# A change to a kernel

A Trainium2 kernel in Tile for eight cores. Each change is traced through the code before it is run; then its result is given, and at the end why.

## The inputs

From the reference program:

~~~python
kernel_name = 'mk_flamingo_gated_d1_seqx_r2_4d1db9'
~~~

The reference program's inputs, by name, type and shape, before any split over the cores:

~~~text
x: bfloat16 [8, 512, 512]
ctx_1024: bfloat16 [8, 512, 512]
g_xattn: bfloat16 [1]
g_ffn: bfloat16 [1]
L0_xattn_Wq: bfloat16 [512, 512]
L0_xattn_bq: bfloat16 [512]
L0_xattn_Wk: bfloat16 [512, 512]
L0_xattn_bk: bfloat16 [512]
L0_xattn_Wv: bfloat16 [512, 512]
L0_xattn_bv: bfloat16 [512]
L0_xattn_Wo: bfloat16 [512, 512]
L0_xattn_bo: bfloat16 [512]
L0_ffn_Wr: bfloat16 [512, 8]
L0_ffn_br: bfloat16 [8]
L0_ffn_W1: bfloat16 [8, 512, 2048]
L0_ffn_b1: bfloat16 [8, 2048]
L0_ffn_W2: bfloat16 [8, 2048, 512]
L0_ffn_b2: bfloat16 [8, 512]
~~~

## The kernel

This version passes the check below.

~~~python
import math
import numpy as np
import ml_dtypes
import concourse.bass as bass
from concourse import mybir
from concourse.masks import make_identity
from concourse.libnrt import ArmIdentity, PhysicalAddress, get_dma_mask_from_physical
F32 = mybir.dt.float32
BF = mybir.dt.bfloat16
U32 = mybir.dt.uint32
I32 = mybir.dt.int32
ACT = mybir.ActivationFunctionType
ALU = mybir.AluOpType
AX = mybir.AxisListType
GROUPS = [list(range(8))]
ARMS = 512
CAP = 615
SLOTS = 640
NKEY = 32
KBITS = (5, 10, 15, 20, 24)
ROUNDS = len(KBITS)
BIG = 1.0e6
SAFE = 60.0 * 60.0 * 32.0
def input_shard_spec():
    s = ("core_a", "core_b", "hbm")
    return {
        "x": (s, None, None),
        "ctx_1024": (s, None, None),
        "L0_ffn_W1": (s, None, None),
        "L0_ffn_b1": (s, None),
        "L0_ffn_W2": (s, None, None),
        "L0_ffn_b2": (s, None),
    }
def _const_table():
    cols = {}
    parts = []
    at = 0
    def add(name, a):
        nonlocal at
        a = np.asarray(a, np.float32)
        if a.ndim == 1:
            a = np.broadcast_to(a[None, :], (128, a.shape[0]))
        parts.append(a)
        cols[name] = (at, at + a.shape[1])
        at += a.shape[1]
    p = np.arange(128)
    add("iota", np.arange(SLOTS))
    add("tri", (p[:, None] < p[None, :]))
    b, t = np.meshgrid(np.arange(8), np.arange(4), indexing="ij")
    add("frow", (t * 1024 + b * 128).reshape(-1))
    add("pcol", p[:, None])
    add("kp1", np.arange(1, NKEY + 1))
    add("slot1", (np.arange(5)[None, :] * 128 + p[:, None] + 1))
    add("eoff", np.arange(8) * SLOTS)
    add("iota8", np.arange(8))
    add("blk", (p[:, None] // 32 == np.arange(32)[None, :]))
    return np.ascontiguousarray(np.concatenate(parts, 1)), cols
def kernel(tc, ins, outs):
    nc = tc.nc
    V, S, G, T = nc.vector, nc.scalar, nc.gpsimd, nc.tensor
    out = outs[0]
    ctab, ccol = _const_table()
    ctab_d = nc.inline_tensor(ctab, name="ctab")
    keys = np.arange(1, NKEY + 1)[None, :, None] * (2.0 ** -np.asarray(KBITS, np.float64))[:, None, None]
    thr_d = nc.inline_tensor(np.broadcast_to(keys, (ROUNDS, NKEY, 32)).reshape(1, -1).astype(ml_dtypes.bfloat16), name="keys")
    import contextlib
    with contextlib.ExitStack() as es:
        sb = es.enter_context(tc.sbuf_pool(name="sb", bufs=1))
        wk = es.enter_context(tc.sbuf_pool(name="wk", bufs=3))
        dr = es.enter_context(tc.tile_pool(name="dr", bufs=1, space=bass.MemoryType.DRAM))
        pa_cm = tc.sbuf_pool(name="pa", bufs=1)
        pa = pa_cm.__enter__()
        pa_cm2 = tc.sbuf_pool(name="wkP", bufs=12)
        wkP = pa_cm2.__enter__()
        psS = es.enter_context(tc.psum_pool(name="psS", bufs=2))
        psO = es.enter_context(tc.psum_pool(name="psO", bufs=2))
        psG = es.enter_context(tc.psum_pool(name="psG", bufs=2))
        pid = nc.sync.partition_id()
        es.enter_context(tc.manual_schedule())
        x_sb = pa.tile([128, 4, 512], BF, name="x_sb")
        xv = ins["x"][0].rearrange("(t p) d -> p t d", p=128)
        wT = {nm: pa.tile([128, 4, 512], BF, name="T_" + nm) for nm in ("Wk", "ctx", "Wq", "Wv", "Wo")}
        src = {"Wk": ins["L0_xattn_Wk"][:, :], "ctx": ins["ctx_1024"][0], "Wq": ins["L0_xattn_Wq"][:, :],
               "Wv": ins["L0_xattn_Wv"][:, :], "Wo": ins["L0_xattn_Wo"][:, :]}
        def load_T(nm, lo=0, hi=512):
            nc.sync.dma_start_transpose(out=wT[nm][:, :, lo:hi], in_=src[nm][lo:hi, :])
        brow = sb.tile([24, 128], BF, name="brow")
        g2 = sb.tile([128, 2], BF, name="g2")
        bv_b = pa.tile([128, 512], BF, name="bv_b")
        bo_b = pa.tile([128, 512], BF, name="bo_b")
        br_b = sb.tile([128, 8], BF, name="br_b")
        wr = sb.tile([128, 4, 8], BF, name="wr")
        b2r = sb.tile([128, 512], BF, name="b2r")
        wsink2 = sb.tile([128, 8], F32, name="wsink2")
        ct = sb.tile([128, ctab.shape[1]], F32, name="ct")
        w1 = sb.tile([128, 4, 2048], BF, name="w1")
        w2 = sb.tile([128, 16, 512], BF, name="w2")
        nc.sync.dma_start(out=x_sb[:, 0:2], in_=xv[:, 0:2])
        nc.scalar.dma_start(out=brow[0:4, :], in_=ins["L0_xattn_bq"][:].rearrange("(c p) -> c p", p=128))
        nc.scalar.dma_start(out=brow[4:8, :], in_=ins["L0_xattn_bk"][:].rearrange("(c p) -> c p", p=128))
        nc.scalar.dma_start(out=brow[8:24, :], in_=ins["L0_ffn_b1"][0].rearrange("(c p) -> c p", p=128))
        load_T("ctx")
        done = {}
        for w in ("Wk", "Wq", "Wk", "Wq"):
            lo_w = done.get(w, 0)
            load_T(w, lo_w, lo_w + 128)
            done[w] = lo_w + 128
        load_T("Wv")
        load_T("Wk", 256)
        load_T("Wq", 256)
        nc.sync.dma_start(out=bv_b[:], in_=ins["L0_xattn_bv"][:].unsqueeze(0).to_broadcast([128, 512]))
        nc.sync.dma_start(out=x_sb[:, 2:4], in_=xv[:, 2:4])
        load_T("Wo")
        nc.sync.dma_start(out=g2[:, 0:1], in_=ins["g_xattn"][:].unsqueeze(0).to_broadcast([128, 1]))
        nc.sync.dma_start(out=g2[:, 1:2], in_=ins["g_ffn"][:].unsqueeze(0).to_broadcast([128, 1]))
        nc.sync.dma_start(out=bo_b[:], in_=ins["L0_xattn_bo"][:].unsqueeze(0).to_broadcast([128, 512]))
        nc.sync.dma_start(out=ct[:], in_=ctab_d[:, :])
        nc.sync.dma_start(out=br_b[:], in_=ins["L0_ffn_br"][:].unsqueeze(0).to_broadcast([128, 8]))
        nc.sync.dma_start(out=wr[:], in_=ins["L0_ffn_Wr"][:].rearrange("(c p) e -> p c e", p=128))
        nc.sync.dma_start(out=b2r[:], in_=ins["L0_ffn_b2"][0:1, :].to_broadcast([128, 512]))
        nc.sync.dma_start(out=w1[:], in_=ins["L0_ffn_W1"][0].rearrange("(c p) h -> p c h", p=128))
        thr = sb.tile([128, ROUNDS, NKEY, 32], BF, name="thr")
        nc.sync.dma_start(out=w2[:], in_=ins["L0_ffn_W2"][0].rearrange("(c p) d -> p c d", p=128))
        nc.sync.dma_start(out=thr[:].rearrange("p r k f -> p (r k f)"), in_=thr_d[0:1, :].to_broadcast([128, ROUNDS * NKEY * 32]))
        def C(name):
            a, b = ccol[name]
            return ct[:, a:b]
        ones_bf = sb.tile([128, 128], BF, name="ones_bf")
        V.memset(ones_bf[:], 1.0)
        warm = pa.tile([128, 512], BF, name="warm")
        V.memset(warm[:], 0.0)
        nhalf = sb.tile([128, 8], F32, name="nhalf")
        G.memset(nhalf[:], -0.5)
        ident = sb.tile([128, 128], BF, name="ident")
        make_identity(nc, ident[:])
        identf = pa.tile([128, 128], F32, name="identf")
        G.tensor_copy(identf[:], ident[:])
        ej = pa.tile([128, 4, 32], BF, name="ej")
        G.memset(ej[:], 0.0)
        for j in range(4):
            G.memset(ej[:, j, j:j + 1], 1.0)
        tg = sb.tile([128, 2], F32, name="tg")
        S.activation(tg[:], nhalf[:, 0:2], ACT.Tanh)
        pw = psO.tile([128, 512], F32, name="po")
        def spin(n):
            for i in range(n):
                T.matmul(pw[:], lhsT=ones_bf[:], rhs=warm[:], start=True, stop=True)
        spin(12)
        bias = sb.tile([128, 24], F32, name="bias")
        pb = psG.tile([128, 4, 128], BF, name="pg")
        T.transpose(pb[:, 0, 0:24], brow[:], ident[0:24, 0:24])
        S.copy(bias[:], pb[:, 0, 0:24])
        def transpose4(src_, dst, cp):
            pt = psG.tile([128, 4, 128], BF, name="pg")
            for dc in range(4):
                T.transpose(pt[:, dc, :], src_[:, dc * 128:(dc + 1) * 128], ident[:])
            cp(dst, pt[:])
        def ln_stats(src_):
            st = wk.tile([128, 6], F32, name="st")
            mv = wk.tile([128, 4], F32, name="mv")
            V.bn_stats(st[:], src_)
            V.bn_aggr(mv[:, 0:2], st[:])
            V.tensor_scalar(out=mv[:, 2:3], in0=mv[:, 1:2], scalar1=1e-5, scalar2=None, op0=ALU.add)
            G.tensor_tensor(out=mv[:, 3:4], in0=mv[:, 2:3], in1=nhalf[:, 0:1], op=ALU.pow)
            return mv
        def ln_apply(src_, dst, mv):
            V.tensor_scalar(out=dst, in0=src_, scalar1=mv[:, 0:1], scalar2=mv[:, 3:4], op0=ALU.subtract, op1=ALU.mult)
        xn = pa.tile([128, 4, 512], BF, name="xn")
        xnT = pa.tile([128, 4, 512], BF, name="xnT")
        QT = pa.tile([128, 4, 512], BF, name="QT")
        KT = pa.tile([128, 4, 512], BF, name="KT")
        Vt = pa.tile([128, 4, 512], BF, name="Vt")
        sqK = pa.tile([128, 4, 512], BF, name="sqK")
        sqQ = pa.tile([128, 4, 512], BF, name="sqQ")
        xb = pa.tile([128, 2, 512], F32, name="xb")
        tbo = pa.tile([128, 512], F32, name="tbo")
        tboh = pa.tile([128, 512], BF, name="tboh")
        tb2 = pa.tile([64, 512], BF, name="tb2")
        G.memset(tb2[:], 0.0)
        OT = pa.tile([128, 4, 512], BF, name="OT")
        x2 = sb.tile([128, 4, 512], F32, name="x2")
        xn2 = sb.tile([128, 4, 512], BF, name="xn2")
        logits = sb.tile([128, 4, 8], F32, name="logits")
        gsend = sb.tile([128, 8, 4], F32, name="gsend")
        oh1 = sb.tile([128, 4, 8], F32, name="oh1")
        oh2 = sb.tile([128, 4, 8], F32, name="oh2")
        ppool = pa
        scale = 1.0 / math.sqrt(32.0)
        def proj_T(dst, w, rhs, j, bcol, eng, lo=0, hi=512):
            pq = psG.tile([128, 512], F32, name="pg")
            for dc in range(4):
                T.matmul(pq[:, 0:hi - lo], lhsT=w[:, dc, j * 128:(j + 1) * 128], rhs=rhs[:, dc, lo:hi], start=(dc == 0), stop=(dc == 3))
            if eng == "act":
                S.activation(dst[:, j, lo:hi], pq[:, 0:hi - lo], ACT.Identity, bias=bias[:, bcol:bcol + 1], scale=1.0)
            else:
                V.tensor_scalar(out=dst[:, j, lo:hi], in0=pq[:, 0:hi - lo], scalar1=bias[:, bcol:bcol + 1], scalar2=None, op0=ALU.add)
        def K(j, eng="dve"):
            proj_T(KT, wT["Wk"], wT["ctx"], j, 4 + j, eng)
            G.tensor_tensor(out=sqK[:, j], in0=KT[:, j], in1=KT[:, j], op=ALU.mult)
        def Q(j, qc, eng="dve"):
            proj_T(QT, wT["Wq"], xnT, j, j, eng, qc * 256, qc * 256 + 256)
            if qc == 1:
                G.tensor_tensor(out=sqQ[:, j], in0=QT[:, j], in1=QT[:, j], op=ALU.mult)
        def proj_V(kt):
            pv_ = psG.tile([128, 512], F32, name="pg")
            for dc in range(4):
                T.matmul(pv_[:], lhsT=wT["ctx"][:, dc, kt * 128:(kt + 1) * 128], rhs=wT["Wv"][:, dc, :], start=(dc == 0), stop=(dc == 3))
            V.tensor_tensor(out=Vt[:, kt, :], in0=pv_[:], in1=bv_b[:], op=ALU.add)
        units = [(qc, j, kh, pr) for qc in range(2) for j in range(4) for kh in range(2) for pr in range(2)]
        def scores(u):
            qc, j, kh, pr = u
            ps = psS.tile([128, 2, 512], F32, name="ps")
            for kl in range(2):
                kt = kh * 2 + kl
                for i in range(2):
                    r = 32 * (2 * pr + i)
                    T.matmul(ps[:, i, kl * 256:(kl + 1) * 256], lhsT=KT[r:r + 32, j, kt * 128:(kt + 1) * 128],
                             rhs=QT[r:r + 32, j, qc * 256:(qc + 1) * 256], start=True, stop=True, tile_position=(r, 0))
            return ps
        def expo(ps):
            P = wkP.tile([128, 2, 512], BF, name="P")
            S.activation(P[:], ps[:], ACT.Exp, scale=scale)
            return P
        os_t = {}
        Ou = pa.tile([128, 4, 256], F32, name="Ou")
        Ssb = pa.tile([128, 256], F32, name="Ssb")
        Rq = pa.tile([128, 2, 4, 4], F32, name="Rq")
        Rh = pa.tile([128, 2, 2, 4, 4], BF, name="Rh")
        def pv(qc, j, kh, Ps):
            direct = qc == 1 and j == 3
            if kh == 0 and j == 0:
                os_t[1] = psO.tile([128, 2, 256], F32, name="po")
            if kh == 0 and j % 2 == 0:
                os_t[0] = psO.tile([128, 2, 256], F32, name="po")
            sm_ = os_t[1][:, 1 if direct else 0, :]
            o_ = os_t[0][:, j % 2, :]
            for kl in range(2):
                kt = kh * 2 + kl
                first = kt == 0
                last = kt == 3
                for h in range(4):
                    T.matmul(o_[32 * h:32 * h + 32, :], lhsT=Vt[:, kt, (4 * j + h) * 32:(4 * j + h + 1) * 32],
                             rhs=Ps[h // 2][:, h % 2, kl * 256:(kl + 1) * 256],
                             start=(first and j % 2 == 0), stop=last, tile_position=(0, 32 * h), skip_group_check=True)
                for h in range(4):
                    T.matmul(sm_[32 * h:32 * h + 32, :], lhsT=(ones_bf[:, 0:32] if direct else ej[:, j, :]),
                             rhs=Ps[h // 2][:, h % 2, kl * 256:(kl + 1) * 256],
                             start=(first and j == 0), stop=(last and (j == 3 or (qc == 1 and j == 2))), tile_position=(0, 32 * h), skip_group_check=True)
            if kh == 1 and not direct:
                V.tensor_copy(Ou[:, j, :], o_)
                if j == (2 if qc else 3):
                    V.tensor_copy(Ssb[:], sm_)
        rc = pa.tile([128, 256], F32, name="rc")
        def norm_D(c0, c1):
            V.reciprocal(rc[:, c0:c1], os_t[1][:, 1, c0:c1])
            V.scalar_tensor_tensor(out=OT[:, 3, 256 + c0:256 + c1], in0=os_t[0][:, 1, c0:c1], scalar=tg[:, 0:1], in1=rc[:, c0:c1], op0=ALU.mult, op1=ALU.mult)
        def norm_T(qc):
            pt = psG.tile([128, 2, 128], F32, name="pg")
            for t in range(2):
                T.transpose(pt[:, t, :], Ssb[:, t * 128:(t + 1) * 128], identf[:])
            n = 3 if qc else 4
            V.reciprocal(Rq[:, :, 0:n].rearrange("p t j h -> p t h j"), pt[:].rearrange("p t (h c) -> p t h c", c=32)[:, :, :, 0:n])
            V.tensor_scalar(out=Rq[:, :, 0:n], in0=Rq[:, :, 0:n], scalar1=tg[:, 0:1], scalar2=None, op0=ALU.mult)
            V.tensor_copy(Rh[:, 0, :, 0:n], Rq[:, :, 0:n])
            V.tensor_tensor(out=Rh[:, 1, :, 0:n], in0=Rq[:, :, 0:n], in1=Rh[:, 0, :, 0:n], op=ALU.subtract)
        def norm_R(qc, j0, nj=2):
            pr_ = psG.tile([128, 2, 256], F32, name="pg")
            for jj in range(nj):
                for t in range(2):
                    for k in range(2):
                        for h in range(4):
                            T.matmul(pr_[32 * h:32 * h + 32, jj, t * 128:(t + 1) * 128], lhsT=Rh[:, k, t, j0 + jj, h:h + 1].to_broadcast([128, 32]),
                                     rhs=ident[:], start=(k == 0), stop=(k == 1), tile_position=(0, 32 * h), skip_group_check=True)
            V.tensor_tensor(out=OT[:, j0:j0 + nj, qc * 256:(qc + 1) * 256], in0=pr_[:, 0:nj], in1=Ou[:, j0:j0 + nj, :], op=ALU.mult)
        tails = {}
        def tail_P(tt):
            py = psS.tile([128, 2, 512], F32, name="ps")[:, 0]
            T.matmul(py[:], lhsT=ident[:], rhs=x_sb[:, tt], start=True, stop=False)
            T.matmul(py[:], lhsT=ones_bf[0:64, :], rhs=tb2[:], start=False, stop=False)
            tails[tt] = py
        def tail_A(tt):
            py = tails[tt] if tt >= 2 else psG.tile([128, 512], F32, name="pg")
            for j in range(4):
                T.matmul(py[:], lhsT=OT[:, j, tt * 128:(tt + 1) * 128], rhs=wT["Wo"][:, j, :], start=(tt < 2 and j == 0), stop=(j == 3))
            if tt < 2:
                V.tensor_tensor(out=x2[:, tt], in0=py[:], in1=xb[:, tt], op=ALU.add)
                tails[tt] = ln_stats(x2[:, tt])
            else:
                tails[tt] = ln_stats(py[:])
                S.copy(x2[:, tt], py[:])
        def tail_N(tt):
            ln_apply(x2[:, tt], xn2[:, tt], tails[tt])
        def tail_B(tt, cp):
            xT = wk.tile([128, 4, 128], BF, name="xT")
            transpose4(xn2[:, tt], xT[:], cp)
            tails[tt] = xT
        def tail_C(tt):
            xT = tails[tt]
            pl = psG.tile([128, 8], F32, name="pg")
            for dc in range(4):
                T.matmul(pl[:], lhsT=xT[:, dc, :], rhs=wr[:, dc, :], start=(dc == 0), stop=(dc == 3))
            V.tensor_tensor(out=logits[:, tt, :], in0=pl[:], in1=br_b[:], op=ALU.add)
        srt = sb.tile([128, 4, 8], F32, name="srt")
        ids = sb.tile([128, 4, 8], U32, name="ids")
        def gate_pre(tt):
            V.max(out=srt[:, tt, :], in_=logits[:, tt, :])
            V.max_index(out=ids[:, tt, :], in_max=srt[:, tt, :], in_values=logits[:, tt, :])
        def gate_fin():
            idf = wk.tile([128, 4, 2], F32, name="idf")
            ex = wk.tile([128, 4, 8], F32, name="ex")
            sm = wk.tile([128, 4], F32, name="sm")
            msk = wk.tile([128, 4, 8], F32, name="msk")
            i8 = C("iota8").unsqueeze(1).to_broadcast([128, 4, 8])
            V.tensor_tensor(out=ex[:], in0=logits[:], in1=srt[:, :, 0:1].to_broadcast([128, 4, 8]), op=ALU.subtract)
            S.activation(ex[:], ex[:], ACT.Exp)
            V.tensor_copy(idf[:], ids[:, :, 0:2])
            V.reduce_sum(out=sm[:], in_=ex[:], axis=AX.X)
            V.tensor_tensor(out=oh1[:], in0=i8, in1=idf[:, :, 0:1].to_broadcast([128, 4, 8]), op=ALU.is_equal)
            V.tensor_tensor(out=oh2[:], in0=i8, in1=idf[:, :, 1:2].to_broadcast([128, 4, 8]), op=ALU.is_equal)
            V.reciprocal(sm[:], sm[:])
            V.tensor_tensor(out=msk[:], in0=oh1[:], in1=oh2[:], op=ALU.add)
            V.tensor_tensor(out=ex[:], in0=ex[:], in1=sm[:].unsqueeze(2).to_broadcast([128, 4, 8]), op=ALU.mult)
            V.tensor_tensor(out=gsend[:].rearrange("p e t -> p t e"), in0=ex[:], in1=msk[:], op=ALU.mult)
        qk = sb.tile([128, 4], F32, name="qk")
        flag = sb.tile([1, 1], I32, name="flag")
        blk = pa.tile([128, 32], BF, name="blk")
        okh = pa.tile([128, 1], BF, name="okh")
        def bound(sq, col):
            pg_ = psG.tile([128, 512], F32, name="pg")
            for j in range(4):
                T.matmul(pg_[32 * j:32 * j + 32, :], lhsT=blk[:], rhs=sq[:, j, :], start=True, stop=True, tile_position=(0, 32 * j), skip_group_check=True)
            V.reduce_max(out=qk[:, col:col + 1], in_=pg_[:], axis=AX.X)
        def bound_ok():
            V.tensor_tensor(out=qk[:, 2:3], in0=qk[:, 0:1], in1=qk[:, 1:2], op=ALU.mult)
            V.tensor_scalar(out=okh[:], in0=qk[:, 2:3], scalar1=SAFE, scalar2=None, op0=ALU.is_le)
        def bound_flag():
            pf = psG.tile([128, 8], F32, name="pg")
            T.matmul(pf[0:1, 0:1], lhsT=okh[:], rhs=ones_bf[:, 0:1], start=True, stop=True)
            V.tensor_copy(flag[:], pf[0:1, 0:1])
        def ln1(tt):
            mv = ln_stats(x_sb[:, tt])
            return mv
        def ln1_apply(tt, mv, cp):
            ln_apply(x_sb[:, tt], xn[:, tt], mv)
            transpose4(xn[:, tt], xnT[:, :, tt * 128:(tt + 1) * 128], cp)
        mvs = {}
        for tt in range(2):
            mvs[tt] = ln1(tt)
        for tt in range(2):
            ln_apply(x_sb[:, tt], xn[:, tt], mvs[tt])
        transpose4(xn[:, 0], xnT[:, :, 0:128], V.tensor_copy)
        transpose4(xn[:, 1], xnT[:, :, 128:256], V.tensor_copy)
        K(0, "act")
        Q(0, 0, "dve")
        wsink = pa.tile([128, 8], F32, name="wsink")
        def base():
            S.activation(tg[:], g2[:], ACT.Tanh)
            G.tensor_copy(blk[:], C("blk"))
            G.tensor_scalar(out=tbo[:], in0=bo_b[:], scalar1=tg[:, 0:1], scalar2=None, op0=ALU.mult)
            for tt in range(2):
                G.tensor_tensor(out=xb[:, tt], in0=tbo[:], in1=x_sb[:, tt], op=ALU.add)
            G.tensor_copy(tboh[:], tbo[:])
            G.tensor_copy(tb2[0:1, :], tbo[0:1, :])
            G.tensor_tensor(out=tb2[32:33, :], in0=tbo[32:33, :], in1=tboh[32:33, :], op=ALU.subtract)
        W = [2.0 ** -b for b in KBITS]
        def xT(tt):
            transpose4(xn[:, tt], xnT[:, :, tt * 128:(tt + 1) * 128], V.tensor_copy)
        bg = {
            0: [lambda: K(1), lambda: V.tensor_copy(wsink[:], pw[:, 0:8])],
            1: [lambda: Q(1, 0)],
            2: [lambda: proj_V(0)],
            3: [lambda: proj_V(1)],
            4: [lambda: proj_V(2)],
            5: [lambda: K(2), lambda: Q(2, 0)],
            6: [lambda: proj_V(3), lambda: mvs.update({2: ln1(2)})],
            7: [lambda: mvs.update({3: ln1(3)})],
            8: [lambda: K(3), lambda: [ln_apply(x_sb[:, t], xn[:, t], mvs[t]) for t in (2, 3)], lambda: base()],
            9: [lambda: Q(3, 0)],
            10: [lambda: xT(2)],
            11: [lambda: xT(3)],
            12: [lambda: Q(0, 1)],
            13: [lambda: Q(1, 1)],
            14: [lambda: Q(2, 1)],
            15: [lambda: Q(3, 1)],
            16: [lambda: bound(sqK, 0)],
            17: [lambda: norm_T(0)],
            18: [lambda: bound(sqQ, 1)],
            19: [lambda: norm_R(0, 0), bound_ok],
            20: [lambda: norm_R(0, 2)],
            22: [lambda: tail_A(0)],
            23: [lambda: tail_N(0), bound_flag],
            24: [lambda: tail_A(1)],
            25: [lambda: tail_B(0, V.tensor_copy)],
            26: [lambda: tail_N(1)],
            27: [lambda: tail_C(0)],
            28: [lambda: tail_B(1, V.tensor_copy)],
            30: [lambda: norm_T(1), lambda: tail_C(1)],
            31: [lambda: gate_pre(0), lambda: gate_pre(1)],
        }
        def spin3(n):
            pwt = psG.tile([128, 512], F32, name="pg")
            for i in range(n):
                T.matmul(pwt[:], lhsT=ones_bf[:], rhs=warm[:], start=True, stop=True)
        pvs = {4: [0], 7: [1], 8: [2], 9: [3], 10: [4], 12: [5]}
        for m in range(6, 16):
            pvs.setdefault(2 * m + 2, []).append(m)
        Ps = {}
        cur = scores(units[0])
        for n in range(32):
            nxt = scores(units[n + 1]) if n + 1 < 32 else None
            Ps[n] = expo(cur)
            cur = nxt
            for m in pvs.get(n, []):
                qc, j, kh, pr = units[2 * m]
                pv(qc, j, kh, (Ps[2 * m], Ps[2 * m + 1]))
            for f in bg.get(n, []):
                f()
        pv(1, 3, 1, (Ps[30], Ps[31]))
        norm_D(0, 128)
        norm_R(1, 0)
        norm_R(1, 2, 1)
        norm_D(128, 256)
        def exact_attention():
            with tc.For_i(0, 4, 1) as qt, tc.For_i(0, 4, 1) as j:
                qs = wk.tile([128, 1, 128], BF, name="qs_")
                ks = wk.tile([128, 1, 512], BF, name="ks_")
                vs = wk.tile([128, 4, 128], BF, name="vs_")
                ot = wk.tile([128, 1, 128], BF, name="ot_")
                V.tensor_copy(qs[:], QT[:, bass.ds(j, 1), bass.ds(qt * 128, 128)])
                V.tensor_copy(ks[:], KT[:, bass.ds(j, 1), :])
                V.tensor_copy(vs[:], Vt[:, :, bass.ds(j * 128, 128)])
                for i in range(4):
                    r = 32 * i
                    ps = psS.tile([128, 2, 512], F32, name="ps")
                    T.matmul(ps[:, 0, :], lhsT=qs[r:r + 32, 0, :], rhs=ks[r:r + 32, 0, :], start=True, stop=True, tile_position=(r, 0))
                    mx = wk.tile([128, 4], F32, name="mx")
                    V.reduce_max(out=mx[:, 0:1], in_=ps[:, 0, :], axis=AX.X)
                    V.tensor_scalar(out=mx[:, 1:2], in0=mx[:, 0:1], scalar1=-scale, scalar2=None, op0=ALU.mult)
                    Pf = wk.tile([128, 512], F32, name="Pf")
                    S.activation(Pf[:], ps[:, 0, :], ACT.Exp, bias=mx[:, 1:2], scale=scale, accum_out=mx[:, 2:3])
                    V.reciprocal(mx[:, 3:4], mx[:, 2:3])
                    Pn = wk.tile([128, 512], BF, name="Pn")
                    V.tensor_scalar(out=Pn[:], in0=Pf[:], scalar1=mx[:, 3:4], scalar2=None, op0=ALU.mult)
                    PT = wk.tile([128, 4, 128], BF, name="PT")
                    transpose4(Pn[:], PT[:], V.tensor_copy)
                    po = psO.tile([128, 2, 256], F32, name="po")
                    for kt in range(4):
                        T.matmul(po[r:r + 32, 0, 0:128], lhsT=vs[:, kt, r:r + 32], rhs=PT[:, kt, :],
                                 start=(kt == 0), stop=(kt == 3), tile_position=(0, r), skip_group_check=True)
                    V.tensor_scalar(out=ot[r:r + 32, 0, :], in0=po[r:r + 32, 0, 0:128], scalar1=tg[r:r + 32, 0:1], scalar2=None, op0=ALU.mult)
                V.tensor_copy(OT[:, bass.ds(j, 1), bass.ds(qt * 128, 128)], ot[:])
            for tt in range(4):
                if tt >= 2:
                    tail_P(tt)
                tail_A(tt)
                tail_N(tt)
                tail_B(tt, V.tensor_copy)
                tail_C(tt)
            for tt in range(4):
                gate_pre(tt)
            gate_fin()
        safe = nc.values_load(flag[0:1, 0:1], min_val=0, max_val=128)
        tail_P(2)
        tail_P(3)
        spin3(1)
        tail_A(2)
        tail_A(3)
        tail_N(2)
        tail_N(3)
        spin3(5)
        tail_B(2, V.tensor_copy)
        tail_C(2)
        tail_B(3, V.tensor_copy)
        gate_pre(2)
        tail_C(3)
        gate_pre(3)
        spin3(5)
        gate_fin()
        with tc.If(safe < 128):
            exact_attention()
        S.activation(wsink2[:], nhalf[:], ACT.Silu)
        pa_cm2.__exit__(None, None, None)
        pa_cm.__exit__(None, None, None)
        pb_ = es.enter_context(tc.sbuf_pool(name="pb", bufs=1, reuse_waits="tile"))
        xall = dr.tile([4, 8, 128, 512], BF, name="xall")
        R = sb.tile([128, 8, 4], F32, name="R")
        with tc.collective(replica_groups=GROUPS, shared_outs=[xall[:], R[:]], sems=5) as cc:
            cc.remote_dma_broadcast_einops(R[:], gsend[:], remote_sem=cc.sems[4], rearrange="R p S f -> S p R f")
            for tt in range(4):
                cc.remote_dma_broadcast_einops(xall[tt], xn2[:, tt, :], remote_sem=cc.sems[tt], repeat="R p f -> S R p f")
            cc.wait_inc(cc.sems[4], 16, acquire=[R[:]])
            for tt in range(4):
                cc.wait_inc(cc.sems[tt], 16, acquire=[xall[tt]])
        Rf = R[:].rearrange("p b t -> p (b t)")
        tab = sb.tile([128, 66], F32, name="tab")
        G.tensor_copy(tab[:, 64:65], C("pcol"))
        G.tensor_copy(tab[:, 32:64], Rf)
        zero32 = sb.tile([128, 32], F32, name="zero32")
        G.memset(zero32[:], 0.0)
        pw2 = psO.tile([128, 512], F32, name="po")
        def spin2(n):
            for i in range(n):
                T.matmul(pw2[:], lhsT=ones_bf[:], rhs=w1[:, 0, 0:512], start=True, stop=True)
        lo = sb.tile([128, 1], F32, name="lo")
        V.memset(lo[:], 1e-30)
        spin2(4)
        u = Rf
        for r in range(ROUNDS):
            nk = NKEY if r < ROUNDS - 1 else NKEY // 2
            ub = wk.tile([128, 32], BF, name="ub")
            V.tensor_copy(ub[:], u.bitcast(BF).rearrange("p (f two) -> p f two", two=2)[:, :, 1])
            cmp = wk.tile([128, NKEY, 32], BF, name="cmp")
            V.tensor_tensor(out=cmp[:, 0:nk], in0=ub[:].unsqueeze(1).to_broadcast([128, nk, 32]), in1=thr[:, r, 0:nk], op=ALU.is_ge)
            pc = psG.tile([128, NKEY, 4], F32, name="pg")
            for f in range(8):
                T.matmul(pc[:, 0:nk], lhsT=ones_bf[:], rhs=cmp[:, 0:nk, f * 4:(f + 1) * 4],
                         start=(f == 0), stop=(f == 7))
            spin2(5)
            if r:
                V.scalar_tensor_tensor(out=lo[:], in0=nsel[:], scalar=W[r - 1], in1=lo[:], op0=ALU.mult, op1=ALU.add)
            cnt = wk.tile([128, NKEY], F32, name="cnt")
            V.reduce_sum(out=cnt[:, 0:nk], in_=pc[:, 0:nk], axis=AX.X)
            sel = wk.tile([128, NKEY], F32, name="sel")
            nsel = wk.tile([128, 1], F32, name="nsel")
            V.tensor_scalar(out=sel[:, 0:nk], in0=cnt[:, 0:nk], scalar1=float(CAP) - 0.5, scalar2=None, op0=ALU.is_ge, op1=ALU.add, accum_out=nsel[:])
            if r + 1 < ROUNDS:
                un = wk.tile([128, 32], F32, name="un")
                V.scalar_tensor_tensor(out=un[:], in0=nsel[:].to_broadcast([128, 32]), scalar=-W[r], in1=u, op0=ALU.mult, op1=ALU.add)
                u = un[:]
        V.scalar_tensor_tensor(out=lo[:], in0=nsel[:], scalar=W[-1], in1=lo[:], op0=ALU.mult, op1=ALU.add)
        mask = sb.tile([128, 32], F32, name="mask")
        V.tensor_scalar(out=mask[:], in0=Rf, scalar1=lo[:], scalar2=None, op0=ALU.is_ge)
        cs = sb.tile([128, 32], F32, name="cs")
        V.tensor_tensor_scan(out=cs[:], data0=mask[:], data1=zero32[:], initial=0.0, op0=ALU.add, op1=ALU.add)
        pbase = psG.tile([128, 8], F32, name="pg")
        T.matmul(pbase[:, 0:1], lhsT=C("tri"), rhs=cs[:, 31:32], start=True, stop=True)
        spin2(3)
        be = sb.tile([128, 2], F32, name="be")
        V.tensor_copy(be[:, 0:1], pbase[:, 0:1])
        V.tensor_tensor(out=be[:, 1:2], in0=pbase[:, 0:1], in1=cs[:, 31:32], op=ALU.add)
        V.scalar_tensor_tensor(out=tab[:, 0:32], in0=cs[:], scalar=be[:, 0:1], in1=mask[:], op0=ALU.add, op1=ALU.mult)
        oh_a = sb.tile([128, SLOTS], F32, name="oh_a")
        OH = sb.tile([128, SLOTS], F32, name="OH")
        er = sb.tile([128, 5, 32], F32, name="er")
        gt = sb.tile([128, 5, 32], F32, name="gt")
        tgs = sb.tile([128, 5, 64], F32, name="tgs")
        rowf = sb.tile([128, 5], F32, name="rowf")
        gs = sb.tile([128, 5], F32, name="gs")
        rowi = sb.tile([128, 5], I32, name="rowi")
        xg = pb_.tile([128, 5, 512], BF, name="xg")
        xrows = xall[:].rearrange("t b p d -> (t b p) d")
        SL = ((0, 2), (2, 5))
        pts = []
        def onehot(c0, c1):
            V.tensor_scalar(out=oh_a[:, c0 * 128:c1 * 128], in0=C("iota")[:, c0 * 128:c1 * 128], scalar1=be[:, 0:1], scalar2=None, op0=ALU.is_ge)
            V.scalar_tensor_tensor(out=OH[:, c0 * 128:c1 * 128], in0=C("iota")[:, c0 * 128:c1 * 128], scalar=be[:, 1:2],
                                   in1=oh_a[:, c0 * 128:c1 * 128], op0=ALU.is_lt, op1=ALU.mult)
            pt = psG.tile([128, 3, 66], F32, name="pg")
            for c in range(c0, c1):
                T.matmul(pt[:, c - c0, 0:65], lhsT=OH[:, c * 128:(c + 1) * 128], rhs=tab[:, 0:65], start=True, stop=True)
            pts.append(pt)
        def rows(k):
            (c0, c1), pt = SL[k], pts[k]
            for c in range(c0, c1):
                V.scalar_tensor_tensor(out=er[:, c], in0=pt[:, c - c0, 0:32], scalar=C("slot1")[:, c:c + 1], in1=C("frow"),
                                       op0=ALU.is_equal, op1=ALU.mult, accum_out=rowf[:, c:c + 1])
            V.tensor_tensor(out=rowi[:, c0:c1], in0=rowf[:, c0:c1], in1=pt[:, 0:c1 - c0, 64], op=ALU.add)
            V.tensor_copy(tgs[:, c0:c1], pt[:, 0:c1 - c0, 0:64])
            for c in range(c0, c1):
                G.indirect_dma_start(out=xg[:, c, :], out_offset=None, in_=xrows,
                                     in_offset=bass.IndirectOffsetOnAxis(ap=rowi[:, c:c + 1].bitcast(U32), axis=0))
        def gates(k):
            (c0, c1), pt = SL[k], pts[k]
            for c in range(c0, c1):
                V.scalar_tensor_tensor(out=gt[:, c], in0=tgs[:, c, 0:32], scalar=C("slot1")[:, c:c + 1], in1=tgs[:, c, 32:64],
                                       op0=ALU.is_equal, op1=ALU.mult, accum_out=gs[:, c:c + 1])
        onehot(0, 2)
        spin2(6)
        rows(0)
        onehot(2, 5)
        spin2(8)
        rows(1)
        xgT = pb_.tile([128, 4, SLOTS], BF, name="xgT")
        transpose4(xg[:, 0, :], xgT[:, :, 0:128], V.tensor_copy)
        S.copy(wsink2[:], pw2[:, 0:8])
        transpose4(xg[:, 1, :], xgT[:, :, 128:256], S.copy)
        gates(0)
        gates(1)
        V.tensor_scalar(out=gs[:], in0=gs[:], scalar1=tg[:, 1:2], scalar2=None, op0=ALU.mult)
        slot = sb.tile([128, 32], F32, name="slot")
        V.tensor_scalar(out=slot[:], in0=cs[:], scalar1=be[:, 0:1], scalar2=-1.0, op0=ALU.add, op1=ALU.add)
        ok = sb.tile([128, 32], F32, name="ok")
        V.scalar_tensor_tensor(out=ok[:], in0=slot[:], scalar=float(CAP) - 0.5, in1=mask[:], op0=ALU.is_lt, op1=ALU.mult)
        ssend = sb.tile([128, 8, 4], F32, name="ssend")
        ssf = ssend[:].rearrange("p b t -> p (b t)")
        V.scalar_tensor_tensor(out=ssf, in0=slot[:], scalar=-BIG, in1=ok[:], op0=ALU.add, op1=ALU.mult)
        V.tensor_scalar(out=ssf, in0=ssf, scalar1=BIG, scalar2=None, op0=ALU.add)
        b2g = pb_.tile([128, 5, 512], F32, name="b2g")
        Q = sb.tile([128, 8, 4], F32, name="Q")
        with tc.collective(replica_groups=GROUPS, shared_outs=[Q[:]], sems=1) as cc:
            cc.remote_dma_broadcast_einops(Q[:], ssend[:], remote_sem=cc.sems[0], rearrange="R p S f -> S p R f")
            cc.wait_inc(cc.sems[0], 16, acquire=[Q[:]])
        for c in range(5):
            G.tensor_scalar(out=b2g[:, c], in0=b2r[:], scalar1=gs[:, c:c + 1], scalar2=None, op0=ALU.mult)
        hT = pb_.tile([128, 16, SLOTS], BF, name="hT")
        def xg_T(c, cp):
            transpose4(xg[:, c, :], xgT[:, :, c * 128:(c + 1) * 128], cp)
        def mm1(lo_, hi_, between):
            n_ = hi_ - lo_
            for i in range(8):
                for a in range(2):
                    hh = 2 * i + a
                    ph = psO.tile([128, 512], F32, name="po") if a else psS.tile([128, 2, 512], F32, name="ps")[:, 0]
                    for dc in range(4):
                        T.matmul(ph[:, 0:n_], lhsT=w1[:, dc, hh * 128:(hh + 1) * 128], rhs=xgT[:, dc, lo_:hi_],
                                 start=(dc == 0), stop=(dc == 3))
                    S.activation(hT[:, hh, lo_:hi_], ph[:, 0:n_], ACT.Silu, bias=bias[:, 8 + hh:9 + hh], scale=1.0)
                for f in between.get(i, ()):
                    f()
        mm1(0, 256, {4: [lambda: xg_T(2, V.tensor_copy)], 5: [lambda: xg_T(3, V.tensor_copy)], 6: [lambda: xg_T(4, V.tensor_copy)]})
        mm1(256, CAP, {})
        ybuf = [dr.tile([8, SLOTS, 256], BF, name="ybuf%d" % h) for h in range(2)]
        qo = sb.tile([128, 8, 4], F32, name="qo")
        V.tensor_tensor(out=qo[:], in0=Q[:], in1=C("eoff").unsqueeze(2).to_broadcast([128, 8, 4]), op=ALU.add)
        yi = sb.tile([128, 2, 4], I32, name="yi")
        for k, oh in enumerate((oh1, oh2)):
            qm = wk.tile([128, 4, 8], F32, name="qm")
            V.tensor_tensor(out=qm[:], in0=qo[:].rearrange("p e t -> p t e"), in1=oh[:], op=ALU.mult)
            qs = wk.tile([128, 4], F32, name="qs")
            V.reduce_sum(out=qs[:], in_=qm[:], axis=AX.X)
            V.tensor_copy(yi[:, k, :], qs[:])
        yg = [pb_.tile([128, 2, 4, 256], BF, name="yg%d" % h) for h in range(2)]
        fall = [pb_.tile([128, 4, 8, 256], BF, name="fall%d" % h) for h in range(2)]
        fin = [pb_.tile([128, 4, 256], BF, name="fin%d" % h) for h in range(2)]
        for h in range(2):
            V.memset(yg[h][:], 0.0)
            G.memset(fall[h][:], 0.0)
        ylast = [pb_.tile([128, 256], BF, name="ylast%d" % h) for h in range(2)]
        for h in range(2):
            G.memset(ylast[h][:], 0.0)
        def mm2(h, c):
            m = min(128, CAP - c * 128)
            py = psO.tile([128, 512], F32, name="po")
            for hh in range(16):
                T.matmul(py[0:m, 0:256], lhsT=hT[:, hh, c * 128:c * 128 + m], rhs=w2[:, hh, h * 256:(h + 1) * 256], start=(hh == 0), stop=(hh == 15))
            yo = ylast[h] if m < 128 else wk.tile([128, 256], BF, name="yo")
            V.scalar_tensor_tensor(out=yo[0:m, :], in0=py[0:m, 0:256], scalar=gs[0:m, c:c + 1], in1=b2g[0:m, c, h * 256:(h + 1) * 256],
                                   op0=ALU.mult, op1=ALU.add)
            return yo
        def chip(arm):
            lo = int(arm) - int(arm) % 8
            by_rank = {}
            for k in range(lo, lo + 8):
                by_rank[ArmIdentity(k, n=ARMS).logical % 8] = k % 128
            return by_rank
        def bcast(cc, sem, h, c, yo):
            cc.remote_dma_broadcast_einops(ybuf[h][:, c * 128:(c + 1) * 128, :], yo[:], remote_sem=sem, repeat="R p f -> S R p f")
        with tc.collective(replica_groups=GROUPS, shared_outs=[ybuf[0][:]], sems=1) as cc:
            for c in range(5):
                bcast(cc, cc.sems[0], 0, c, mm2(0, c))
            cc.wait_inc(cc.sems[0], 80, acquire=[ybuf[0][:]])
        with tc.collective(replica_groups=GROUPS, shared_outs=[ybuf[1][:], fall[0][:], fall[1][:]], sems=7) as cc:
            def gather(h, tt):
                yrows = ybuf[h][:].rearrange("e s d -> (e s) d")
                for k in range(2):
                    G.indirect_dma_start(out=yg[h][:, k, tt, :], out_offset=None, in_=yrows,
                                         in_offset=bass.IndirectOffsetOnAxis(ap=yi[:, k, tt:tt + 1].bitcast(U32), axis=0),
                                         oob_is_err=False)
            def combine(h, tt):
                t1 = wk.tile([128, 256], F32, name="t1")
                V.tensor_tensor(out=t1[:], in0=x2[:, tt, h * 256:(h + 1) * 256], in1=yg[h][:, 0, tt, :], op=ALU.add)
                V.tensor_tensor(out=fin[h][:, tt], in0=t1[:], in1=yg[h][:, 1, tt, :], op=ALU.add)
            def send(h, tts, sem):
                for arm in tc.SwitchCoreId([mybir.EngineType.Pool], n=ARMS):
                    rank, ids = arm.logical % 8, chip(arm)
                    if rank:
                        to = PhysicalAddress.from_phys(ids[0], node_id=arm.node_id_4)
                        for tt in tts:
                            cc.remote_dma(fall[h][:, tt, rank, :], fin[h][:, tt, :], remote_sem=cc.sems[sem], pid=to.pnc, routing_id=to.rid,
                                          dma_engine_mask=get_dma_mask_from_physical(int(arm) % 128, ids[0]))
                    else:
                        n = len(tts) * sum(get_dma_mask_from_physical(ids[r], ids[0]).bit_count() for r in range(1, 8))
                        cc.wait_inc(cc.sems[sem], n, acquire=[fall[h][:, tts[0]:tts[-1] + 1]])
            for c in range(4):
                bcast(cc, cc.sems[0], 1, c, mm2(1, c))
                gather(0, c)
            combine(0, 0)
            bcast(cc, cc.sems[0], 1, 4, mm2(1, 4))
            cc.wait_inc(cc.sems[0], 80, acquire=[ybuf[1][:]])
            for tt in range(1, 4):
                combine(0, tt)
            send(0, [0, 1], 1)
            send(0, [2, 3], 2)
            for tt in range(4):
                gather(1, tt)
            for tt in range(4):
                combine(1, tt)
                send(1, [tt], 3 + tt)
        ov = out.rearrange("b (t p) (h d) -> p t b h d", p=128, h=2)
        with tc.If(pid == 0):
            for h in range(2):
                for tt in range(4):
                    nc.sync.dma_start(out=ov[:, tt, 0, h, :], in_=fin[h][:, tt])
                    nc.sync.dma_start(out=ov[:, tt, 1:8, h, :], in_=fall[h][:, tt, 1:8])
~~~

## The check

Each version is built for the chip and then run in the instruction-level simulator with its race detector on. The run must end, and the outputs must be finite and agree with the reference within bounds. A version can fail by a data race, a semaphore race, a deadlock, NaN or inf, wrong values, a read of memory that it has not written, or a refusal by the build. The simulator fills memory that was never written with NaN and refuses most reads of bytes that still belong to an earlier tile. Tile gives a tile its slot at its first write; tiles of one tag take their slots in the order in which the code first writes them, while other ready work may be reordered; a deadlock over slots is found when the kernel is built. The race detector takes semaphore waits and drains, with what follows from them, as order. Queue order serves between TensorE's matmuls and transposes, except in the row-tile case below; on another engine it does not order a compute instruction's write after an earlier compute instruction's read, whatever the distance. It also counts as data races, when nothing orders them, two engines on one PSUM bank and 32-partition quadrant, reads included; two matmuls from different row tiles of one tiling mode into one bank and quadrant; and two Pool instructions in which different Q7 cores both read or both write the same 16 partitions, the cores being counted from each operand's start partition. A wait on an engine's compute instruction covers its earlier compute instructions. Most reads of SBUF or PSUM bytes last written under another tensor's name are refused, padding included.

## Change 1, to the kernel above

~~~diff
--- before.py
+++ after.py
@@ -631,7 +631,6 @@
             V.tensor_copy(yi[:, k, :], qs[:])
         yg = [pb_.tile([128, 2, 4, 256], BF, name="yg%d" % h) for h in range(2)]
         fall = [pb_.tile([128, 4, 8, 256], BF, name="fall%d" % h) for h in range(2)]
-        fin = [pb_.tile([128, 4, 256], BF, name="fin%d" % h) for h in range(2)]
         for h in range(2):
             V.memset(yg[h][:], 0.0)
             G.memset(fall[h][:], 0.0)
@@ -655,50 +654,67 @@
             return by_rank
         def bcast(cc, sem, h, c, yo):
             cc.remote_dma_broadcast_einops(ybuf[h][:, c * 128:(c + 1) * 128, :], yo[:], remote_sem=sem, repeat="R p f -> S R p f")
-        with tc.collective(replica_groups=GROUPS, shared_outs=[ybuf[0][:]], sems=1) as cc:
-            for c in range(5):
-                bcast(cc, cc.sems[0], 0, c, mm2(0, c))
-            cc.wait_inc(cc.sems[0], 80, acquire=[ybuf[0][:]])
-        with tc.collective(replica_groups=GROUPS, shared_outs=[ybuf[1][:], fall[0][:], fall[1][:]], sems=7) as cc:
-            def gather(h, tt):
+        with tc.collective(replica_groups=GROUPS, shared_outs=[ybuf[0][:], ybuf[1][:], fall[0][:], fall[1][:]], sems=8) as cc:
+            def gather(h, tt, k):
                 yrows = ybuf[h][:].rearrange("e s d -> (e s) d")
-                for k in range(2):
-                    G.indirect_dma_start(out=yg[h][:, k, tt, :], out_offset=None, in_=yrows,
-                                         in_offset=bass.IndirectOffsetOnAxis(ap=yi[:, k, tt:tt + 1].bitcast(U32), axis=0),
-                                         oob_is_err=False)
+                G.indirect_dma_start(out=yg[h][:, k, tt, :], out_offset=None, in_=yrows,
+                                     in_offset=bass.IndirectOffsetOnAxis(ap=yi[:, k, tt:tt + 1].bitcast(U32), axis=0),
+                                     oob_is_err=False)
             def combine(h, tt):
                 t1 = wk.tile([128, 256], F32, name="t1")
                 V.tensor_tensor(out=t1[:], in0=x2[:, tt, h * 256:(h + 1) * 256], in1=yg[h][:, 0, tt, :], op=ALU.add)
-                V.tensor_tensor(out=fin[h][:, tt], in0=t1[:], in1=yg[h][:, 1, tt, :], op=ALU.add)
-            def send(h, tts, sem):
+                V.tensor_tensor(out=fall[h][:, tt, 0, :], in0=t1[:], in1=yg[h][:, 1, tt, :], op=ALU.add)
+            def send(h, t0, t1, sem):
                 for arm in tc.SwitchCoreId([mybir.EngineType.Pool], n=ARMS):
                     rank, ids = arm.logical % 8, chip(arm)
                     if rank:
                         to = PhysicalAddress.from_phys(ids[0], node_id=arm.node_id_4)
-                        for tt in tts:
-                            cc.remote_dma(fall[h][:, tt, rank, :], fin[h][:, tt, :], remote_sem=cc.sems[sem], pid=to.pnc, routing_id=to.rid,
-                                          dma_engine_mask=get_dma_mask_from_physical(int(arm) % 128, ids[0]))
+                        cc.remote_dma(fall[h][:, t0:t1, rank, :], fall[h][:, t0:t1, 0, :], remote_sem=cc.sems[sem], pid=to.pnc,
+                                      routing_id=to.rid, dma_engine_mask=get_dma_mask_from_physical(int(arm) % 128, ids[0]))
                     else:
-                        n = len(tts) * sum(get_dma_mask_from_physical(ids[r], ids[0]).bit_count() for r in range(1, 8))
-                        cc.wait_inc(cc.sems[sem], n, acquire=[fall[h][:, tts[0]:tts[-1] + 1]])
-            for c in range(4):
-                bcast(cc, cc.sems[0], 1, c, mm2(1, c))
-                gather(0, c)
+                        n = sum(get_dma_mask_from_physical(ids[r], ids[0]).bit_count() for r in range(1, 8))
+                        cc.wait_inc(cc.sems[sem], n, acquire=[fall[h][:, t0:t1]])
+            for c in range(5):
+                bcast(cc, cc.sems[0], 0, c, mm2(0, c))
+            bcast(cc, cc.sems[1], 1, 0, mm2(1, 0))
+            cc.wait_inc(cc.sems[0], 80, acquire=[ybuf[0][:]])
+            gather(0, 0, 0)
+            bcast(cc, cc.sems[1], 1, 1, mm2(1, 1))
+            gather(0, 0, 1)
+            gather(0, 1, 0)
+            bcast(cc, cc.sems[1], 1, 2, mm2(1, 2))
+            gather(0, 1, 1)
             combine(0, 0)
-            bcast(cc, cc.sems[0], 1, 4, mm2(1, 4))
-            cc.wait_inc(cc.sems[0], 80, acquire=[ybuf[1][:]])
-            for tt in range(1, 4):
-                combine(0, tt)
-            send(0, [0, 1], 1)
-            send(0, [2, 3], 2)
-            for tt in range(4):
-                gather(1, tt)
-            for tt in range(4):
-                combine(1, tt)
-                send(1, [tt], 3 + tt)
+            gather(0, 2, 0)
+            bcast(cc, cc.sems[1], 1, 3, mm2(1, 3))
+            gather(0, 2, 1)
+            gather(0, 3, 0)
+            bcast(cc, cc.sems[1], 1, 4, mm2(1, 4))
+            combine(0, 1)
+            send(0, 0, 2, 2)
+            gather(0, 3, 1)
+            combine(0, 2)
+            combine(0, 3)
+            cc.wait_inc(cc.sems[1], 80, acquire=[ybuf[1][:]])
+            gather(1, 0, 0)
+            gather(1, 0, 1)
+            send(0, 2, 4, 3)
+            gather(1, 1, 0)
+            gather(1, 1, 1)
+            combine(1, 0)
+            send(1, 0, 1, 4)
+            gather(1, 2, 0)
+            gather(1, 2, 1)
+            combine(1, 1)
+            send(1, 1, 2, 5)
+            gather(1, 3, 0)
+            gather(1, 3, 1)
+            combine(1, 2)
+            send(1, 2, 3, 6)
+            combine(1, 3)
+            send(1, 3, 4, 7)
         ov = out.rearrange("b (t p) (h d) -> p t b h d", p=128, h=2)
         with tc.If(pid == 0):
             for h in range(2):
                 for tt in range(4):
-                    nc.sync.dma_start(out=ov[:, tt, 0, h, :], in_=fin[h][:, tt])
-                    nc.sync.dma_start(out=ov[:, tt, 1:8, h, :], in_=fall[h][:, tt, 1:8])
+                    nc.sync.dma_start(out=ov[:, tt, :, h, :], in_=fall[h][:, tt])
~~~

### Trace

1. The hunks, in order.
 - Hunk 1 drops the two `fin` tiles (pool `pb`, [128,4,256] BF, 2 KiB per partition each).
 - Hunk 2a merges two collectives into one, with `shared_outs=[ybuf[0][:], ybuf[1][:], fall[0][:], fall[1][:]], sems=8`.
 - Hunk 2b splits `gather` by `k`. It moves the result of `combine` into `fall[h][:, tt, 0, :]`.
 - Hunk 2c makes `send` one DMA over `t0:t1`, with source slot 0, destination slot `rank`, and a new count `n`.
 - Hunk 2d is a new order of broadcasts, waits, gathers, combines and sends over sems 0 to 7.
 - Hunk 2e makes the output one DMA per (h, tt), from `fall[h][:, tt]`.

2. Does any line still name `fin`? `combine` wrote it, `send` read it and the output read it. All three now name `fall`. Space falls by 4 KiB per partition, so no sum is needed.

3. Semaphore indices. Broadcasts with h=0 use `cc.sems[0]`, and those with h=1 use `cc.sems[1]`. `send(0,0,2,2)` uses 2, `send(0,2,4,3)` uses 3, and the h=1 sends use 4, 5, 6 and 7. The top index is 7 and `sems=8` covers it. Before, the two collectives took 1+7 = 8, so the sum is unchanged.

4. Can one wait be met by another's increments? Sem 0 gets five broadcasts (c=0..4) before `cc.wait_inc(cc.sems[0], 80, ...)`. The passing code has `wait_inc(cc.sems[4], 16)` for one broadcast, so five give 80. Sem 1 likewise gets c=0..4 of h=1 and waits for 80. A fast peer may send h=1 data while a slow core is still waiting for h=0. Those increments go to sem 1, so they cannot fill sem 0. Each of the sems 2 to 7 has one wait, on rank 0. No mixing is found.

5. Is the new `n` right? The old one was `len(tts) * sum(...)`, since each of the `len(tts)` DMAs brought one increment per engine in the mask. For [0,1] that meant two DMAs per rank. Now one DMA covers `t0:t1`, so one increment arrives per mask engine per rank, and `n = sum(...)`. For the one-tile sends `len(tts)` was 1, and the count is equal. The DMA page of the Trainium skill says each participating engine's last descriptor posts the increment after that engine's data, which does not grow with bytes. The wait still covers both tiles of a pair.

6. Shapes of the remote DMA. `fall[h][:, 0:2, rank, :]` is [128,2,256] with a tile step of 8*256 elements. The source `fall[h][:, 0:2, 0, :]` has the same shape. The partition dim leads on both sides and later dims stay inside the row: tt=1, slot 7 ends at 2*2048 = 4096 of 8192 elements. The last send, `3:4`, ends at 8192. In bounds.

7. Could the incoming writes overlap the new local slot? On rank 0 the peers write slots 1 to 7: bytes from 512*rank inside each 4096-byte tile block. Rank 0's V writes bytes 0 to 511 of the block. On rank r the source is slot 0, and `to` always names `ids[0]`, so nobody writes into a nonzero rank's `fall`. The span of a strided [2,256] destination runs past tt=1, slot 0, but it touches only its own two 512-byte runs. Disjoint bytes.

8. Who orders V's write against the memset? `G.memset(fall[h][:], 0.0)` comes before the collective, and both accesses are local and named `fall[h]`, so the dependency is generated. Peers must not write before the memset ends: `fall` is among the `shared_outs` at entry, as it was in the second collective. The entry now happens earlier in the program, but still after the memsets.

9. Does the acquire disturb slot 0? `send(0,0,2,2)` on rank 0 acquires `fall[0][:, 0:2]`, slot 0 included. `combine(0, 0)` and `combine(0, 1)` were written before it, so an access recorded there is ordered after them. `combine(0, 2)` and `combine(0, 3)` write tiles 2 and 3, outside `0:2`. On h=1, `send(1, 0, 1, 4)` covers tile 0 only and the next combine writes tile 1. No later combine writes an acquired tile. Whether the builder objects to a local write inside a shared output is not in the printed lines, and the Trainium skill does not say.

10. Gathers against combines. The h=0 order is (0,0),(0,1) | (1,0),(1,1) | `combine(0, 0)` | (2,0),(2,1),(3,0) | `combine(0, 1)` | (3,1) | `combine(0, 2)`, `combine(0, 3)`, as (tt,k). Every combine follows both of its gathers. For h=1, tiles 0 and 1 are gathered before `combine(1, 0)`, tile 2 before `combine(1, 1)`, and tile 3 before `combine(1, 2)`. All eight (tt,k) pairs occur for each h. Gathers of `ybuf[0]` follow the sem 0 wait, and gathers of `ybuf[1]` the sem 1 wait, each with its acquire.

11. Does anything cycle? Tag `yo` has 3 slots and 8 tiles (c=0..3 twice; c=4 uses `ylast[h]`). Each slot is freed when its broadcast has read it. `bcast(cc, cc.sems[1], 1, 0, ...)` is written before the sem 0 wait and takes the fifth `yo`, needing the second broadcast done, which depends on no later wait. On V, `combine(0, 0)` stands before the copy-out of `mm2(1, 3)`. It waits for gathers that need sem 0 only, and all sem 0 broadcasts come earlier on every core. So `mm2(1, 3)` is not held for ever.

12. The Pool blocking on rank 0. `send(0, 0, 2, 2)` waits there for seven peers. They reach their send after sem 0 and `combine(0, 1)`, with nothing more needed from rank 0. Rank 0's own broadcasts of h=1, c=4 included, are already issued, so the peers' sem 1 wait can also finish. `send(0, 2, 4, 3)` follows the sem 1 wait, and all its inputs precede it. The h=1 sends wait on peers that never wait for rank 0 again. No cycle.

13. PSUM and temporaries. `mm2` keeps tag `po` with two banks and one copy-out each, `t1` is consumed by the next instruction, and `pw2` was last read by `S.copy(wsink2[:], pw2[:, 0:8])`. The `combine` output is SBUF, bf16, with 256 contiguous elements and all operands starting at partition 0: legal on V.

14. The output. `ov[:, tt, :, h, :]` is [128,8,256] in the order p, b, d, and so is `fall[h][:, tt]`. Slot 0 is rank 0's own result, as `fin` was, and slots 1 to 7 were acquired on rank 0. All eight batches, four tiles and two halves are written once. Slot 0 is never left at the memset zero on pid 0, because its combines run on every core.

15. Weighing. The semaphore counts, slots, shapes, gather order and cross-core waits all close. The riskiest new access is V's write of `fall[h][:, tt, 0, :]` inside an open shared output. It is closed by the `rank` index in `fall[h][:, t0:t1, rank, :]` with `if rank:`, which keeps remote writes off slot 0. What is left is an unseen builder rule on such a write. The forecast is a pass.

Verdict before the run: it passes the check (chance of passing: 80 in 100).

### Result

The version was refused by the build.

~~~text
AssertionError: expected contiguous dims after the partition dim: ap=[[8192, 128], [2048, 2], [1, 256]]
~~~

## Trying a fix

The build requires the dims after the partition dim to be contiguous. In `[[8192, 128], [2048, 2], [1, 256]]`, 8192 is a `fall` row of 4*8*256 elements over 128 partitions, 2048 is the tile step of 8*256, 2 is `t1 - t0`, and 256 is the run. Contiguous tiles would need a step of 256. `send(0, 0, 2, 2)` is the first call to give this pattern, on both sides of the merged `cc.remote_dma`; `send(0, 2, 4, 3)` repeats it. The change set it off by replacing one copy per tile with the range `t0:t1`. A repair must send each tile's run separately and multiply `n` by the tile count. Moving the rank dim ahead of the tile dim would also make the pair contiguous, but it would make every `acquire` strided.

~~~diff
--- before.py
+++ after.py
@@ -670,8 +670,9 @@
                     if rank:
                         to = PhysicalAddress.from_phys(ids[0], node_id=arm.node_id_4)
-                        cc.remote_dma(fall[h][:, t0:t1, rank, :], fall[h][:, t0:t1, 0, :], remote_sem=cc.sems[sem], pid=to.pnc,
-                                      routing_id=to.rid, dma_engine_mask=get_dma_mask_from_physical(int(arm) % 128, ids[0]))
+                        for tt in range(t0, t1):
+                            cc.remote_dma(fall[h][:, tt, rank, :], fall[h][:, tt, 0, :], remote_sem=cc.sems[sem], pid=to.pnc,
+                                          routing_id=to.rid, dma_engine_mask=get_dma_mask_from_physical(int(arm) % 128, ids[0]))
                     else:
-                        n = sum(get_dma_mask_from_physical(ids[r], ids[0]).bit_count() for r in range(1, 8))
+                        n = (t1 - t0) * sum(get_dma_mask_from_physical(ids[r], ids[0]).bit_count() for r in range(1, 8))
                         cc.wait_inc(cc.sems[sem], n, acquire=[fall[h][:, t0:t1]])
             for c in range(5):
~~~

Each side of a send is now one run of 256 elements per partition, the destination form that passed before. Pairs issue two copies per peer and count two, single tiles one, so no increment is unannounced. The merged collective, slot 0 and the new order stay. The remaining risk is a second fault hidden by the refusal, such as the local writes of slot 0 in a shared output; it is judged smaller than the case for a pass. Chance of passing: 82 in 100.

The patched version passed the check.

The pass confirms one-tile sends with the multiplied `n`; the patched version was not run on a chip. It removes the refused operands and gives up sending a pair of tiles as one DMA. Corrections: "must send each tile's run separately" is false, since the same text names another layout; "every `acquire`" covers only those of `fall`, not `ybuf`; "count two" holds per engine in the mask, not per peer.

## Why change 1 failed

The deciding rule is the builder's: an SBUF operand of `cc.remote_dma`, as called here, must be contiguous in its dims after the partition dim. It comes from the assertion's own text. Both operands have the same pattern, so the message does not tell which one was refused, or whether both are tested. Before the change each send moved one tile, a single run per partition on both sides, and that protected these lines; the one-tile sends of h=1 still had that form in the failing version.

On a chip. The build refuses this version, so no program exists and nothing reaches a chip.

The trace in hindsight. Step 6 reached the very operand. It wrote that `fall[h][:, 0:2, rank, :]` is "[128,2,256] with a tile step of 8*256 elements", then asked only whether both shapes agree and stay in bounds. It assumed that a remote DMA takes any free pattern. The SBUF operands of the remote DMAs in the two collectives that the change merged gave one reason to doubt that: `fall[h][:, tt, rank, :]`, `fin[h][:, tt, :]` and `yo[:]` are each one run per partition. That made the operand suspect; the assertion itself is not printed before the run. Step 15 named V's write to slot 0 as the riskiest access instead, and the patched version passes with that write in place.

Step 12 rests on a false premise too, though its conclusion of no cycle stands: `cc.wait_inc` as called here does not block Pool on rank 0, inside the switch arm either. It declares a count, and this core's later accesses to the acquired buffers wait. Step 11's conclusion does not depend on that. Step 8's account of entry to the collective rests on lines that are not printed.

To carry over. When a change merges several `cc.remote_dma` calls into one over a slice, write out the access pattern of each SBUF operand and check that the dims after the partition dim form one contiguous run; matching shapes and bounds are not enough.
